# A change to a kernel

A Trainium2 kernel in raw Bass. Each change is traced through the code before it is run; then its result is given, and at the end why.

## The inputs

From the reference program:

~~~python
kernel_name = 'mk_macaron_d1_jaxref_r8_d8ef2b'
_drawn_inputs = setup_inputs
def setup_inputs(seed: int=0):
    np.random.seed(seed)
    _w = jnp.asarray
    def _L0_attn_setup():
        import jax, jax.numpy as jnp
        import numpy as np
        D_MODEL = 128
        N_HEADS = 16
        D_HEAD = D_MODEL // N_HEADS
        BATCH = 2
        SEQ = 256
        key = jax.random.key(seed)
        ks = jax.random.split(key, 5)
        s = 1.0 / np.sqrt(D_MODEL)
        return {'x': jax.random.normal(ks[0], (BATCH, SEQ, D_MODEL), dtype=jnp.float32), 'W_qkv': jax.random.normal(ks[1], (3 * D_MODEL, D_MODEL), dtype=jnp.float32) * s, 'b_qkv': jax.random.normal(ks[2], (3 * D_MODEL,), dtype=jnp.float32) * 0.01, 'W_out': jax.random.normal(ks[3], (D_MODEL, D_MODEL), dtype=jnp.float32) * s, 'b_out': jax.random.normal(ks[4], (D_MODEL,), dtype=jnp.float32) * 0.01}
    _L0_attn_in = _L0_attn_setup()
    def _L0_ffn_setup():
        import jax, jax.numpy as jnp
        import numpy as np
        B, S, D = (2, 256, 128)
        H, E, P, K = (8, 8, 128, 2)
        SCALE = 1.0 / np.sqrt(P)
        def _get_sel_gate(x, w, route_scale):
            logits = jnp.einsum('bsd,ed->bse', x, w).astype(jnp.float32)
            raw = logits.reshape(x.shape[0], x.shape[1], H, E)
            probs = jax.nn.sigmoid(raw)
            vals, idx = jax.lax.top_k(probs, K)
            vals = vals / jnp.clip(vals.sum(-1, keepdims=True), 1e-09)
            vals = vals * route_scale
            gate = (jax.nn.one_hot(idx, E, dtype=vals.dtype) * vals[..., None]).sum(-2)
            return gate
        key = jax.random.key(seed)
        ks = jax.random.split(key, 8)
        std = 1.0 / np.sqrt(D)
        return {'x': jax.random.normal(ks[0], (B, S, D), jnp.float32), 'q_w': jax.random.normal(ks[1], (H * P, D), jnp.float32) * std, 'k_w': jax.random.normal(ks[2], (H * P, D), jnp.float32) * std, 'v_w': jax.random.normal(ks[3], (H * E, D, P), jnp.float32) * std, 'o_w': jax.random.normal(ks[4], (H * E, P, D), jnp.float32) * (1.0 / np.sqrt(H * P)), 'sel_v_w': jax.random.normal(ks[5], (H * E, D), jnp.float32) * std, 'sel_o_w': jax.random.normal(ks[6], (H * E, D), jnp.float32) * std, 'route_scale': jnp.ones((1,), jnp.float32)}
    _L0_ffn_in = _L0_ffn_setup()
    _d = {'L0_attn_x': _L0_attn_in['x'], 'L0_attn_W_qkv': _L0_attn_in['W_qkv'], 'L0_attn_b_qkv': _L0_attn_in['b_qkv'], 'L0_attn_W_out': _L0_attn_in['W_out'], 'L0_attn_b_out': _L0_attn_in['b_out'], 'L0_ffn_q_w': _L0_ffn_in['q_w'], 'L0_ffn_k_w': _L0_ffn_in['k_w'], 'L0_ffn_v_w': _L0_ffn_in['v_w'], 'L0_ffn_o_w': _L0_ffn_in['o_w'], 'L0_ffn_sel_v_w': _L0_ffn_in['sel_v_w'], 'L0_ffn_sel_o_w': _L0_ffn_in['sel_o_w'], 'L0_ffn_route_scale': _L0_ffn_in['route_scale']}
    _x0 = _d['L0_attn_x']
    _d['L0_attn_x'] = jax.random.normal(jax.random.fold_in(jax.random.key(seed), 1), (4, 512, 128), dtype=_x0.dtype)
    del _x0
    return _d
def setup_inputs(seed=0):
    import zlib
    import numpy as np
    out = dict(_drawn_inputs(seed))
    spreads = {}
    factors = {'L0_attn_b_qkv': 5.929, 'L0_attn_b_out': 5.428}
    for name, (base, spread) in spreads.items():
        noise = np.random.default_rng([zlib.crc32(name.encode()), seed]).standard_normal(out[name].shape)
        drawn = base * np.exp(spread * noise) if base else spread * noise
        out[name] = jnp.asarray(drawn.astype(out[name].dtype))
    for name, factor in factors.items():
        out[name] = (out[name] * factor).astype(out[name].dtype)
    return out
~~~

## The kernel

This version passes the check below. Parts that the changes do not touch are left out, as marked.

~~~python
from contextlib import ExitStack
import numpy as np
import concourse.bass as bass
from concourse import mybir
F32 = mybir.dt.float32
F32R = mybir.dt.float32r
BF16 = mybir.dt.bfloat16
ALU = mybir.AluOpType
ACT = mybir.ActivationFunctionType
AX = mybir.AxisListType
B, S, D = 4, 512, 128
P = 128
QT = S // P
H, E = 8, 8
HE = H * E
G = 4
NH, DH = 16, 8
NG, GH = 4, 4
R = 32
LN_EPS = 1e-5
FFN_SCALE = 1.0 / float(np.sqrt(P))
MHA_SCALE = 1.0 / float(np.sqrt(DH))
HEADS = B * H
TILES = HEADS * QT
V_AHEAD, O_BEHIND = 3, 8
GU = QT * GH
MU = NG * GU
GROUPS = B * NG
STEPS = B * MU
LAG = 30
EARLY, LAST_SMALL = 6, 280
CLEAR_SLOT, INPUT_SLOT = 72, 102
FIRST_RANKS = ((0, 4), (4, 8), (8, 12), (12, 16), (16, 19), (19, 21))
FIRST_MHA, FIRST_AGAIN = B, 2 * B
AGAIN, TURN_AGAIN, LOGITS_AGAIN, RANK_AGAIN = 160, 172, 178, 190
STACK_HEADS = {26: ("stack", 0), 27: ("stack", 1), 28: ("constant", 0)}
STEPS_BESIDE = {125: 2, 126: 2, 127: 2, 128: 4, 129: 4, 130: 4, 131: 3, 132: 3, 133: 3, 134: 3}
SLOTS_BEHIND = (260, 266, 272, 278, 290, 294, 298, 302)
def score_bank_uses(f):
    uses = [("transposes", 0), ("logits", 0)] if f == 0 else []
    uses.append(("query", HEADS * f))
    for t in range(TILES):
        g, h, k = t // QT, t // QT % H, t % QT
        n = (HEADS * f + g) // H
        uses.append(("score", TILES * f + t))
        if k == 1 and g < HEADS - 1:
            uses.append(("query", HEADS * f + g + 1))
        if (h, k) == (1, 0) and not (f == 1 and g >= HEADS - H):
            uses.append(("transposes", 2 * B * f + g // H + 1))
        if (h, k) == (1, 2) and g < HEADS - H:
            uses.append(("logits", n + 1))
        if f == 0 and k == 2 and g in STACK_HEADS:
            uses.append(STACK_HEADS[g])
    return uses
def group_of(i, at):
    return (i - at) // GU if i >= at and (i - at) % GU == 0 and i - at < STEPS else None
def batch_of(i, at):
    return (i - at) // MU if i >= at and (i - at) % MU == 0 and i - at < STEPS else None
PUT_STACK, PUT_MAXIMA, TURN_OUT = (33, 40), GU + 6, GU + 5
PUT_VALUES, TURN_NEXT, TURN_OUTPUT, PUT_OUTPUT = 12, 29, MU + 13, MU + 17
MHA_END = STEPS + LAG + PUT_OUTPUT - MU + 2
def attention_uses(s):
    i, uses = s - LAG, []
    if s < STEPS:
        uses.append(("attention", s))
    if 0 <= i < STEPS:
        uses.append(("turned", i))
    for c in range(2):
        b = batch_of(s, PUT_STACK[c])
        if b is not None and b < B - 1:
            uses.append(("stack", 2 * (b + 1) + c))
    if group_of(s, PUT_MAXIMA) is not None:
        uses.append(("maxima", group_of(s, PUT_MAXIMA)))
    if group_of(i, TURN_OUT) is not None:
        uses.append(("out", group_of(i, TURN_OUT)))
    if batch_of(s, PUT_VALUES) is not None:
        uses.append(("values", batch_of(s, PUT_VALUES)))
    b = batch_of(s, TURN_NEXT)
    if b is not None and b < B - 1:
        uses.append(("transposes", FIRST_MHA + b + 1))
    if s == TURN_AGAIN:
        uses.append(("transposes", FIRST_AGAIN))
    if s == LOGITS_AGAIN:
        uses.append(("logits", B))
    if batch_of(i, TURN_OUTPUT) is not None:
        uses.append(("outT", batch_of(i, TURN_OUTPUT)))
    if batch_of(i, PUT_OUTPUT) is not None:
        uses.append(("output", batch_of(i, PUT_OUTPUT)))
    return uses
def ring(what, s):
    if what == "attention":
        return (0, 1) if s < EARLY else (4, 0, 1)
    if what == "turned":
        return 6, 2, 3
    return (5,) if s < LAST_SMALL else (2,)
def attention_banks():
    place, last = {}, {}
    for s in range(MHA_END):
        for use in attention_uses(s):
            banks = ring(use[0], s)
            at = min(banks, key=lambda b: (place[last[b]][2] if b in last else -1, banks.index(b)))
            place[use] = (at, last.get(at), len(place))
            last[at] = use
    return place, last
PLACE, LAST_USE = attention_banks()
USES = [score_bank_uses(f) for f in range(2)]
TURN = {use: at for f in range(2) for at, use in enumerate(USES[f])}
def schedule():
    order, s, t = [], 0, -V_AHEAD
    for at in range(-V_AHEAD, TILES + O_BEHIND):
        order.append((0, at))
        order += [(2, s + i) for i in range(STEPS_BESIDE.get(at, 0))]
        s += STEPS_BESIDE.get(at, 0)
    for at in range(s, MHA_END):
        order.append((2, at))
        if at in SLOTS_BEHIND:
            order.append((1, t))
            t += 1
    return order + [(1, at) for at in range(t, TILES + O_BEHIND)]
SCHEDULE = schedule()
class Chain:
    def __init__(self, eng, sem):
        self.eng, self.sem, self.done = eng, sem, 0
    def then(self, ins):
        ins.then_inc(self.sem, 1)
        self.done += 1
        return ins
    def settle(self):
        self.eng.wait_ge(self.sem, self.done)
    def link(self, ins):
        self.then(ins)
        self.settle()
def macaron_kernel(nc, x, W_qkv, b_qkv, W_out, b_out, q_w, k_w, v_w, o_w, sel_v_w, sel_o_w, route_scale, out):
    ctx = ExitStack()
    with ctx:
        def sb(name, shape, dt=F32, at=ctx):
            return at.enter_context(nc.sbuf_tensor(name, shape, dt))
        def sem(name):
            return ctx.enter_context(nc.semaphore(name))
        xs = sb("xs", [P, B * QT, D])
        wv = sb("wv", [P, 2, 2, E, P], F32R)
        wo = sb("wo", [P, 2, 2, E, D], F32R)
        mh = sb("mh", [P, 2, H, D], F32R)
        ident = sb("ident", [P, P])
        selT = sb("selT", [D, 2 * HE])
        wqs = sb("wqs", [D, 2, P], F32R)
        wks = sb("wks", [D, 2, P], F32R)
        wvT = sb("wvT", [D, NH * DH])
        woT = sb("woT", [NH * DH, D])
        bvb = sb("bvb", [P, NH * DH])
        bout = sb("bout", [1, D])
        bst = sb("bst", [P, 4])
        bvw = sb("bvw", [NH * DH, P])
        ones = sb("ones", [1, P])
        thr = sb("thr", [P, E])
        rsb = sb("rsb", [P, 2 * H])
        ph = sb("ph", [P, QT])
        eps = sb("eps", [P, QT])
        xn = sb("xn", [P, QT, D])
        gsum = sb("gsum", [P, QT * 2 * H])
        po = sb("po", [P, QT, HE])
        st = sb("st", [P, QT, 6])
        mv = sb("mv", [P, QT, 2])
        tick = sb("tick", [P, 1])
        ve = sb("ve", [P, QT])
        rstd = sb("rstd", [P, QT])
        xT = sb("xT", [D, 2, S])
        xhl = [sb(f"xhl{i}", [D, 2, S], F32R) for i in range(2)]
        gate = sb("gate", [P, 2, QT, 2 * HE])
        gn = sb("gn", [P, 2, QT, E])
        nmin = sb("nmin", [P, 2, QT])
        den = sb("den", [P, 2, QT])
        rden = sb("rden", [P, 2, QT])
        cnt = sb("cnt", [P, QT * 2 * H, E], BF16)
        cmp_ = sb("cmp", [P, QT * 2 * H, E], BF16)
        qhl = sb("qhl", [D, 2, 2, S], F32R)
        chl = sb("chl", [P, 2, 2, S], F32R)
        vsum = sb("vsum", [P, 2, P])
        vv = sb("vv", [P, 3, 2, QT, P], F32R)
        pp = sb("pp", [P, 2, S])
        vt = sb("vt", [P, 2, G * P])
        ot = sb("ot", [P, 2, G * D])
        turned = ExitStack()
        with turned:
            pt = sb("pt", [P, 2, 2, QT, S], F32R, turned)
            base = ExitStack()
            with base:
                qk = sb("qk", [P, NG, 2, S], F32R, base)
                qf = sb("qf", [P, 2, S], F32, base)
                qs = sb("qs", [P, 2, 2, S], F32R, base)
                mt = sb("mt", [P, S], F32, base)
                vext = sb("vext", [P, 2, QT, NH, R // 2], F32, base)
                mmax = sb("mmax", [P, 2, QT, GH], F32, base)
                mrow = sb("mrow", [P, QT, GH, R], F32R, base)
                oT = sb("oT", [P, S], F32, base)
                oN = sb("oN", [P, QT, NH, DH], F32, base)
                oO = sb("oO", [P, S], F32, base)
                mrd = sb("mrd", [P, QT, GH], F32, base)
            base = ExitStack()
            with base:
                wqf = sb("wqf", [D, P], F32, base)
                wkf = sb("wkf", [D, P], F32, base)
                rawv = sb("rawv", [P, 2, E, P], F32, base)
                rawo = sb("rawo", [P, 2, E, D], F32, base)
                qraw = sb("qraw", [P, H, D], F32, base)
                kraw = sb("kraw", [P, H, D], F32, base)
                wraw = sb("wraw", [P, 3, D], F32, base)
                woraw = sb("woraw", [P, D], F32, base)
                selraw = sb("selraw", [P, D], F32, base)
                braw = sb("braw", [1, 3 * D], F32, base)
                rsraw = sb("rsraw", [1, 1], F32, base)
                brow = sb("brow", [1, 4, P], F32, base)
        turned = ExitStack()
        with turned:
            pm = sb("pm", [P, 2 * GH, S], F32, turned)
        wv_split = nc.dram_tensor("wv_split", [H, P, 2 * E * P], F32, kind="Internal").ap()
        qk_rows = nc.dram_tensor("qk_rows", [2, 2, P, 4, S], F32, kind="Internal").ap()
        wo_split = nc.dram_tensor("wo_split", [H, P, 2 * E * D], F32, kind="Internal").ap()
        bank = [ctx.enter_context(nc.psum_tensor(f"bank{i}", [P, 512], F32)) for i in range(8)]
        gb = bank[0:4]
        sbk = bank[4:6]
        tb = bank[6]
        cb = bank[7]
        x_first = sem("x_first")
        x_rest = sem("x_rest")
        sel_in = sem("sel_in")
        heads_in = sem("heads_in")
# ... lines 228 to 232 left out
        act_own = sem("act_own")
# ... lines 234 to 237 left out
        mha_hi = sem("mha_hi")
        setup_copied = sem("setup_copied")
        route_copied = sem("route_copied")
        setup_rows = sem("setup_rows")
# ... lines 242 to 332 left out
        SMALL = 5 * 16
        def score_bank(use):
            return sbk[TURN[use] % 2]
        def place(use):
            return score_bank(use) if use in TURN else bank[PLACE[use][0]]
        def stored_twice(w, b):
            return w[:, b].rearrange("p s e d -> p (s e d)").bitcast(F32)
        block = ctx.enter_context(nc.Block())
        @block.sync
        def _(sp):
            def raw_values(j):
                sp.dma_start(rawv[:, j % 2], wv_v[:, j * E:(j + 1) * E, :]).then_inc(rawv_in[j % 2], 16)
            def raw_outputs(j):
                sp.dma_start(rawo[:, j % 2], wo_v[:, j * E:(j + 1) * E, :]).then_inc(rawo_in[j % 2], 16)
            def keep_values(j):
                if j < 2:
                    sp.wait_ge(wv_lo_first, j + 1)
                else:
                    sp.wait_ge(wv_lo, 2 * (j - 1))
                sp.dma_start(wv_split[j], stored_twice(wv, j % 2)).then_inc(wv_kept[j % 2], 16)
            def keep_outputs(j):
                sp.wait_ge(wo_lo, 2 * (j + 1))
                sp.dma_start(wo_split[j], stored_twice(wo, j % 2)).then_inc(wo_kept[j % 2], 16)
            def load_values(j):
                if j < H + 2:
                    sp.wait_ge(wv_kept[j % 2], 16 * H // 2)
                sp.wait_ge(v1_mm, QT * (j - 1))
                sp.dma_start(stored_twice(wv, j % 2), wv_split[j % H]).then_inc(wv_in[j % 2], 16)
            def load_outputs(j):
                if j < H + 2:
                    sp.wait_ge(wo_kept[j % 2], 16 * H // 2)
                sp.wait_ge(o1_mm, QT * (j - 1))
                sp.dma_start(stored_twice(wo, j % 2), wo_split[j % H]).then_inc(wo_in[j % 2], 16)
            def store(b):
                sp.wait_ge(o_fold, TILES + H * QT * (b + 1))
                sp.dma_start(out_v[:, b * QT:(b + 1) * QT, :], xs[:, b * QT:(b + 1) * QT, :]).then_inc(stored, 16)
            def keep_fixed_rows():
                sp.wait_ge(fixed_rows, 1)
                for i in range(2):
                    for c in range(2):
                        sp.dma_start(qk_rows[i, c, :, 3, :], qf[:, c, :]).then_inc(fixed_kept, 16)
# ... lines 374 to 393 left out
            def attention_rows(b):
                for c in range(2):
                    keep_rows(b, c)
                for g in range(NG):
                    load_rows(b, g)
# ... lines 399 to 431 left out
                if j == 27:
                    attention_rows(0)
                if j == HEADS - 1:
                    for b in range(1, B):
                        attention_rows(b)
                if j >= HEADS + H + 2 and j % H == 2:
                    store((j - HEADS) // H - 1)
            store(B - 1)
            sp.wait_ge(stored, 16 * B)
        @block.tensor
        def _(pe):
            mm, tr = nc.tensor.matmul, nc.tensor.transpose
            def split3(o, hi, lo, rhi, rlo):
                mm(o, hi, rhi, start=True, stop=False)
                mm(o, hi, rlo, start=False, stop=False)
                return mm(o, lo, rhi, start=False, stop=True)
            def prep_transpose(n, o):
                pe.wait_ge(xn_ready, n + 1)
                for k in range(QT):
                    last = tr(o[:, k * P:(k + 1) * P], xn[:, k, :], ident[:])
                last.then_inc(xt_mm, 1)
            def prep_logits(n, t, o):
                pe.wait_ge(xt_ready, t + 1)
                pe.wait_ge(x_hi, n + 1)
                for k in range(QT):
                    last = mm(o[:, k * P:(k + 1) * P], xT[:, t % 2, k * P:(k + 1) * P], selT[:], start=True, stop=True)
                last.then_inc(lg_mm, 1)
            pe.wait_ge(sel_in, 2 * 16)
            pe.wait_ge(ident_set, 1)
            tr(tb[:, 0:P], selraw[:], ident[:]).then_inc(tr_sel, 1)
            prep_transpose(0, score_bank(("transposes", 0)))
            pe.wait_ge(sel_ready, 1)
            prep_logits(0, 0, score_bank(("logits", 0)))
            pe.wait_ge(heads_in, 2 * 16)
            for h in range(H):
                last = mm(gb[2 + h // 4][:, (h % 4) * P:(h % 4 + 1) * P], qraw[:, h, :], kraw[:, h, :],
                          start=True, stop=True)
            last.then_inc(mh_mm, 1)
            pe.wait_ge(small_in, SMALL)
            tr(tb[:, P:2 * P], woraw[:], ident[:])
            for t in range(3):
                tr(cb[:, t * P:(t + 1) * P], wraw[:, t, :], ident[:])
            pe.wait_ge(ones_set, 1)
            pe.wait_ge(setup_rows, 1)
            for c in range(4):
                mm(cb[:, 3 * P + c:3 * P + c + 1], brow[0:1, c, :], ones[0:1, 0:1], start=True, stop=True)
            mm(tb[:, 3 * P:3 * P + 1], ones[0:1, :], rsraw[0:1, :], start=True, stop=True).then_inc(rows_mm, 1)
            def released(use):
                what, i = use
                if what == "attention":
                    pe.wait_ge(m_max, i + 1)
                elif what == "turned":
                    pe.wait_ge(m_exp, i + 1)
                elif what == "stack":
                    pe.wait_ge(qk_full, i + 1)
                elif what == "maxima":
                    pe.wait_ge(mt_copied, i + 1)
                elif what == "out":
                    pe.wait_ge(on_ready, i + 1)
                elif what == "values":
                    pe.wait_ge(vext_ready, i + 1)
                elif what == "transposes" and i == FIRST_AGAIN:
                    pe.wait_ge(x_hi, B + 1)
                elif what == "transposes":
                    pe.wait_ge(mx_hi, i - FIRST_MHA + 1)
                elif what == "logits":
                    pe.wait_ge(lg_exp, B + 1)
                elif what == "outT":
                    pe.wait_ge(ont_ready, i + 1)
                else:
                    pe.wait_ge(x_mha, i + 2)
            def stack(b, c):
                if c == 0:
                    pe.wait_ge(mx_lo, b + 1)
                w, xb = (wqs, wks)[c], xhl[b % 2]
                split3(place(("stack", 2 * b + c))[:], w[:, 0, :], w[:, 1, :], xb[:, 0, :], xb[:, 1, :])\
                    .then_inc(qk_mm, 1)
            def constant():
                o = place(("constant", 0))[:, 0:D]
                mm(o, bvw[:], woT[:], start=True, stop=False)
                mm(o, ones[0:1, :], bout[0:1, :], start=False, stop=True).then_inc(const_mm, 1)
            def ffn(f):
                def head(g):
                    return HEADS * f + g, (HEADS * f + g) // H, g % H
                def bank_free(use):
                    if TURN[use] < 2:
                        if f == 1:
                            released(LAST_USE[4 + TURN[use]])
                        return
                    what, i = USES[f][TURN[use] - 2]
                    if what == "score":
                        pe.wait_ge(s_exp, i + 1)
                    elif what == "query":
                        pe.wait_ge(q_lo, i + 1)
                    elif what == "logits":
                        pe.wait_ge(lg_exp, i + 1)
                    elif what == "stack":
                        pe.wait_ge(qk_full, i + 1)
                    elif what == "constant":
                        pe.wait_ge(const_ready, 1)
                    elif i == FIRST_MHA:
                        pe.wait_ge(mx_hi, 1)
                    else:
                        pe.wait_ge(xt_ready, i + 1)
                        pe.wait_ge(x_hi, i % B + B * f + 1)
                def attention_early(use):
                    bank_free(use)
                    if use[0] == "stack":
                        stack(use[1] // 2, use[1] % 2)
                    else:
                        constant()
                def query(g):
                    j, n, h = head(g)
                    if j == 0:
                        pe.wait_ge(mh_lo, 2)
                    if h == 0:
                        pe.wait_ge(prep_done, n + 1)
                    bank_free(("query", j))
                    split3(score_bank(("query", j))[:], mh[:, 0, h, :], mh[:, 1, h, :],
                           xhl[n % 2][:, 0, :], xhl[n % 2][:, 1, :]).then_inc(q_mm, 1)
                def score(i):
                    j, n, _ = head(i // QT)
                    u, k = QT * j + i % QT, i % QT
                    if k == 0:
                        pe.wait_ge(q_lo, j + 1)
                    bank_free(("score", u))
                    c = slice(k * P, (k + 1) * P)
                    split3(score_bank(("score", u))[:], qhl[:, j % 2, 0, c], qhl[:, j % 2, 1, c],
                           xhl[n % 2][:, 0, :], xhl[n % 2][:, 1, :]).then_inc(s_mm, 1)
                def values(i, half):
                    j, n, h = head(i // QT)
                    u, k = QT * j + i % QT, i % QT
                    c = slice(k * P, (k + 1) * P)
                    done, free = ((v0_mm, v_act), (v1_mm, v_dve))[half]
                    if k == 0 and half == 0:
                        if h == 0:
                            pe.wait_ge(prep_done, n + 1)
                        if j < 2:
                            pe.wait_ge(wv_lo_first, j + 1)
                        elif j < H:
                            pe.wait_ge(wv_lo, 2 * (j - 1))
                        else:
                            pe.wait_ge(wv_in[j % 2], 16 * ((j - H) // 2 + 1))
                    if u >= 1:
                        pe.wait_ge(free, u)
                    if u == TILES:
                        released(LAST_USE[half])
                    e = slice(half * G, (half + 1) * G)
                    split3(gb[half][:], xhl[n % 2][:, 0, c], xhl[n % 2][:, 1, c],
                           wv[:, j % 2, 0, e, :], wv[:, j % 2, 1, e, :]).then_inc(done, 1)
                def transposes(i):
                    u = TILES * f + i
                    pe.wait_ge(s_exp, u + 1)
                    if u == 0:
                        pe.wait_ge(route_copied, 1)
                    else:
                        pe.wait_ge(pt_dve, u)
                    if u == TILES:
                        released(LAST_USE[6])
                    for c in range(QT):
                        last = tr(tb[:, c * P:(c + 1) * P], pp[:, u % 2, c * P:(c + 1) * P], ident[:])
                    last.then_inc(t_mm, 1)
                def context(g, c):
                    j, _, _ = head(g)
                    if c == 0:
                        pe.wait_ge(pt_dve, QT * (j + 1))
                        if j >= 1:
                            pe.wait_ge(c_lo, j)
                        if j == HEADS:
                            pe.wait_ge(ot_ready, GROUPS)
                    pe.wait_ge(vv_lo, QT * j + c + 1)
                    w, p = vv[:, j % 3, :, c, :], pt[:, j % 2, :, c, :]
                    mm(cb[:], w[:, 0], p[:, 0], start=(c == 0), stop=False)
                    mm(cb[:], w[:, 0], p[:, 1], start=False, stop=False)
                    last = mm(cb[:], w[:, 1], p[:, 0], start=False, stop=(c == QT - 1))
                    if c == QT - 1:
                        last.then_inc(av_mm, 1)
                def outputs(i, half):
                    j, _, h = head(i // QT)
                    u, k = QT * j + i % QT, i % QT
                    c = slice(k * P, (k + 1) * P)
                    done, free = ((o0_mm, o_act), (o1_mm, o_dve))[half]
                    if k == 0 and half == 0:
                        pe.wait_ge(c_lo, j + 1)
                        if j < H:
                            pe.wait_ge(wo_lo, 2 * (j + 1))
                        else:
                            pe.wait_ge(wo_in[j % 2], 16 * ((j - H) // 2 + 1))
                    if u >= 1:
                        pe.wait_ge(free, u)
                    if u == TILES:
                        released(LAST_USE[2 + half])
                    e = slice(half * G, (half + 1) * G)
                    split3(gb[2 + half][:], chl[:, j % 2, 0, c], chl[:, j % 2, 1, c],
                           wo[:, j % 2, 0, e, :], wo[:, j % 2, 1, e, :]).then_inc(done, 1)
                def slot(t):
                    if t == -V_AHEAD:
                        query(0)
                    g, k = t // QT, t % QT
                    j, n, h = head(g)
                    running = 0 <= t < TILES
                    if t + V_AHEAD < TILES:
                        values(t + V_AHEAD, 0)
                    if running:
                        score(t)
                    if 0 <= t - 1 < TILES:
                        transposes(t - 1)
                    if t + V_AHEAD < TILES:
                        values(t + V_AHEAD, 1)
                    if running and k == 1 and g < HEADS - 1:
                        query(g + 1)
                    if running and (h, k) == (1, 0) and not (f == 1 and g >= HEADS - H):
                        use = ("transposes", 2 * B * f + g // H + 1)
                        bank_free(use)
                        prep_transpose(2 * B * f + g // H + 1, score_bank(use))
                    if running and (h, k) == (1, 2) and g < HEADS - H:
                        bank_free(("logits", n + 1))
                        prep_logits(n + 1, 2 * B * f + g // H + 1, score_bank(("logits", n + 1)))
                    if f == 0 and k == 2 and g in STACK_HEADS:
                        attention_early(STACK_HEADS[g])
                    if 0 <= t - O_BEHIND < TILES:
                        outputs(t - O_BEHIND, 0)
                        outputs(t - O_BEHIND, 1)
                    if 1 <= g <= HEADS:
                        context(g - 1, k)
                return slot
            def mha():
                first_free = {0: (v_act, TILES), 1: (v_dve, TILES), 2: (o_act, TILES), 3: (o_dve, TILES),
                              4: (s_exp, TILES), 5: (s_exp, TILES), 6: (pt_dve, TILES)}
                def free(use):
                    at, before, _ = PLACE[use]
                    if before is None:
                        pe.wait_ge(*first_free[at])
                    else:
                        released(before)
                def value_product(b):
                    use = ("values", b)
                    free(use)
                    o = place(use)
                    for k in range(QT):
                        last = mm(o[:, k * P:(k + 1) * P], xT[:, (FIRST_MHA + b) % 2, k * P:(k + 1) * P], wvT[:],
                                  start=True, stop=True)
                    last.then_inc(mv_mm, 1)
                def score(s):
                    G, k, j = s // GU, s // GH % QT, s % GH
                    if s % GU == 0:
                        pe.wait_ge(qk_in[G % NG], 32 * (G // NG + 1))
                    free(("attention", s))
                    r = slice(R * j, R * j + R)
                    mm(place(("attention", s))[:], qk[r, G % NG, 0, k * P:(k + 1) * P], qk[r, G % NG, 1, :],
                       start=True, stop=True).then_inc(ms_mm, 1)
                def maxima(G):
                    free(("maxima", G))
                    pe.wait_ge(m_split, G + 1)
                    o = place(("maxima", G))
                    for k in range(QT):
                        last = tr(o[:, k * P:(k + 1) * P],
                                  mrow[:, k, :, :].rearrange("p j r -> p (j r)").bitcast(F32), ident[:])
                    last.then_inc(m_tr, 1)
                def score_t(i):
                    G, c, j = i // GU, i // GH % QT, i % GH
                    if i % GU == 0:
                        pe.wait_ge(m_added, G + 1)
                    free(("turned", i))
                    r = slice(R * j, R * j + R)
                    mm(place(("turned", i))[:], qk[r, G % NG, 1, c * P:(c + 1) * P], qk[r, G % NG, 0, :],
                       start=True, stop=True).then_inc(mb_mm, 1)
                def context(a):
                    G, c = a // QT, a % QT
                    b, g = G // NG, G % NG
                    pe.wait_ge(m_exp, GH * (a + 1))
                    if c == 0 and g == 0:
                        pe.wait_ge(vext_ready, b + 1)
                    if c == 0 and G == 0:
                        pe.wait_ge(c_lo, HEADS)
                    elif c == 0:
                        pe.wait_ge(ot_ready, G)
                    for j in range(GH):
                        last = mm(cb[R * j:R * j + R // 2, :], vext[:, b % 2, c, GH * g + j, :],
                                  pm[:, (GH * a + j) % (2 * GH), :],
                                  start=(c == 0), stop=(c == QT - 1), skip_group_check=True)
                    last.then_inc(mav_mm, 1)
                def out_transposes(G):
                    free(("out", G))
                    pe.wait_ge(ot_ready, G + 1)
                    o = place(("out", G))
                    for k in range(QT):
                        last = tr(o[:, k * P:(k + 1) * P], oT[:, k * P:(k + 1) * P], ident[:])
                    last.then_inc(ott_mm, 1)
                def output_transposes(b):
                    free(("outT", b))
                    pe.wait_ge(on_ready, NG * (b + 1))
                    o = place(("outT", b))
                    for k in range(QT):
                        last = tr(o[:, k * P:(k + 1) * P], oN[:, k, :, :].rearrange("p h d -> p (h d)"), ident[:])
                    last.then_inc(ont_mm, 1)
                def output_product(b):
                    free(("output", b))
                    pe.wait_ge(ont_ready, b + 1)
                    o = place(("output", b))
                    for k in range(QT):
                        last = mm(o[:, k * P:(k + 1) * P], oO[:, k * P:(k + 1) * P], woT[:], start=True, stop=True)
                    last.then_inc(proj_mm, 1)
                def step(s):
                    i = s - LAG
                    if s < STEPS:
                        score(s)
                    if 0 <= i < STEPS:
                        score_t(i)
                    if i % GH == 2 and GH <= i < STEPS + GH:
                        context(i // GH - 1)
                    for c in range(2):
                        b = batch_of(s, PUT_STACK[c])
                        if b is not None and b < B - 1:
                            free(("stack", 2 * (b + 1) + c))
                            stack(b + 1, c)
                    if group_of(s, PUT_MAXIMA) is not None:
                        maxima(group_of(s, PUT_MAXIMA))
                    if group_of(i, TURN_OUT) is not None:
                        out_transposes(group_of(i, TURN_OUT))
                    if batch_of(s, PUT_VALUES) is not None:
                        value_product(batch_of(s, PUT_VALUES))
                    b = batch_of(s, TURN_NEXT)
                    if b is not None and b < B - 1:
                        use = ("transposes", FIRST_MHA + b + 1)
                        free(use)
                        prep_transpose(FIRST_MHA + b + 1, place(use))
                    if s == TURN_AGAIN:
                        use = ("transposes", FIRST_AGAIN)
                        free(use)
                        prep_transpose(FIRST_AGAIN, place(use))
                    if s == LOGITS_AGAIN:
                        free(("logits", B))
                        prep_logits(B, FIRST_AGAIN, place(("logits", B)))
                    if batch_of(i, TURN_OUTPUT) is not None:
                        output_transposes(batch_of(i, TURN_OUTPUT))
                    if batch_of(i, PUT_OUTPUT) is not None:
                        output_product(batch_of(i, PUT_OUTPUT))
                return step
            slots, step = (ffn(0), ffn(1)), mha()
            for phase, at in SCHEDULE:
                (step if phase == 2 else slots[phase])(at)
        @block.scalar
        def _(act):
            activation = nc.scalar.activation
            own = Chain(act, act_own)
            def prep(t, o, n=None):
                act.wait_ge(xt_mm, t + 1)
                activation(xT[:, t % 2, :], o[:], ACT.Copy).then_inc(xt_ready, 1)
                if n is not None:
                    activation(xhl[n % 2][:, 0, :], o[:], ACT.Copy).then_inc(x_hi, 1)
                else:
                    activation(xhl[t % 2][:, 0, :], o[:], ACT.Copy).then_inc(mx_hi, 1)
            def prep_exp(n, o):
                act.wait_ge(lg_mm, n + 1)
                activation(xn[:].rearrange("p t d -> p (t d)"), o[:], ACT.Exp, scale=-1.0).then_inc(lg_exp, 1)
            def split_values(j, e):
                act.wait_ge(rawv_in[j % 2], 16 * (j // 2 + 1))
                if j >= 2:
                    act.wait_ge(v1_mm, QT * (j - 1))
                    act.wait_ge(wv_kept[j % 2], 16 * (j // 2))
                activation(wv[:, j % 2, 0, e, :], rawv[:, j % 2, e, :], ACT.Copy).then_inc(wv_hi, 1)
            def split_outputs(j, e):
                act.wait_ge(rawo_in[j % 2], 16 * (j // 2 + 1))
                if j >= 2:
                    act.wait_ge(o1_mm, QT * (j - 1))
                    act.wait_ge(wo_kept[j % 2], 16 * (j // 2))
                activation(wo[:, j % 2, 0, e, :], rawo[:, j % 2, e, :], ACT.Copy).then_inc(wo_hi, 1)
            halves = (slice(0, G), slice(G, E))
            act.wait_ge(tr_sel, 1)
            activation(selT[:], tb[:, 0:P], ACT.Copy).then_inc(sel_ready, 1)
            prep(0, score_bank(("transposes", 0)), 0)
            split_values(0, slice(0, E))
            prep_exp(0, score_bank(("logits", 0)))
            act.wait_ge(mh_mm, 1)
            for h in range(2):
                activation(mh[:, 0, 4 * h:4 * h + 4, :], gb[2 + h][:].rearrange("p (h d) -> p h d", h=4), ACT.Copy,
                           scale=-FFN_SCALE).then_inc(mh_hi, 1)
            split_values(1, slice(0, E))
            act.wait_ge(rows_mm, 1)
            activation(woT[:], tb[:, P:2 * P], ACT.Copy)
            wh = cb[:, 0:3 * P].rearrange("p (h c) -> p h c", h=NH)
            activation(wqf[:].rearrange("p (h r) -> p h r", h=NH), wh[:, :, 0:DH], ACT.Copy, scale=MHA_SCALE)
            own.link(activation(wkf[:].rearrange("p (h r) -> p h r", h=NH), wh[:, :, DH:2 * DH], ACT.Copy))
            activation(wqs[:, 0], wqf[:], ACT.Copy)
            activation(wks[:, 0], wkf[:], ACT.Copy).then_inc(mha_hi, 1)
            activation(wvT[:].rearrange("p (h c) -> p h c", h=NH), wh[:, :, 2 * DH:3 * DH], ACT.Copy)
            activation(bst[:], cb[:, 3 * P:3 * P + 4], ACT.Copy)
            bv = cb[:, 3 * P + 2:3 * P + 3]
            activation(bvw[:], bv.to_broadcast([NH * DH, P]), ACT.Copy).then_inc(setup_copied, 1)
            def stack(b, c):
                act.wait_ge(qk_mm, 2 * b + c + 1)
                if b == 0:
                    act.wait_ge(fixed_kept, 64)
# ... lines 826 to 831 left out
            def constant():
                act.wait_ge(const_mm, 1)
                activation(bvb[:], place(("constant", 0))[:, 0:D], ACT.Copy).then_inc(const_ready, 1)
            def ffn(f):
                def head(g):
                    return HEADS * f + g, (HEADS * f + g) // H, g % H
                def query(g):
                    j, _, _ = head(g)
                    act.wait_ge(q_mm, j + 1)
                    activation(qhl[:, j % 2, 0, :], score_bank(("query", j))[:], ACT.Copy).then_inc(q_hi, 1)
                def context(g):
                    j, _, _ = head(g)
                    act.wait_ge(av_mm, j + 1)
                    activation(chl[:, j % 2, 0, :], cb[:], ACT.Copy).then_inc(c_hi, 1)
                def values(i):
                    j, n, h = head(i // QT)
# ... lines 848 to 857 left out
                def values_hi(i):
                    j, _, _ = head(i // QT)
                    u, k = QT * j + i % QT, i % QT
                    act.wait_ge(v_fold, u + 1)
                    activation(vv[:, j % 3, 0, k, :], vsum[:, u % 2, :], ACT.Copy).then_inc(vv_hi, 1)
# ... lines 863 to 892 left out
                def slot(t):
                    if t == -V_AHEAD:
                        query(0)
                    g, k = t // QT, t % QT
                    _, n, h = head(g)
                    running = 0 <= t < TILES
                    if k == 0 and 2 <= g < HEADS + 2:
                        context(g - 2)
                    if t + V_AHEAD < TILES:
                        values(t + V_AHEAD)
                    if 0 <= t + V_AHEAD - 1 < TILES:
                        values_hi(t + V_AHEAD - 1)
                    if 0 <= t - 1 < TILES:
                        copy_pt(t - 1)
                    if running:
                        softmax(t)
                    if running and k == 1 and g < HEADS - 1:
                        query(g + 1)
                    if running and (h, k) == (1, 0) and not (f == 1 and g >= HEADS - H):
                        o = score_bank(("transposes", 2 * B * f + g // H + 1))
                        if g < HEADS - H:
                            prep(2 * B * f + g // H + 1, o, n + 1)
                        else:
                            prep(FIRST_MHA, o)
                    if running and (h, k) == (1, 2) and g < HEADS - H:
                        prep_exp(n + 1, score_bank(("logits", n + 1)))
                    if f == 0 and k == 2 and g in STACK_HEADS:
                        what, i = STACK_HEADS[g]
                        if what == "stack":
                            stack(i // 2, i % 2)
                        else:
                            constant()
                    if f == 0 and k < 2 and 1 <= g <= H:
                        split_outputs(g - 1, halves[k])
                    if f == 0 and 1 <= k < 3 and 0 <= g < H - 2:
                        split_values(g + 2, halves[k - 1])
                    if 0 <= t - O_BEHIND < TILES:
                        outputs(t - O_BEHIND)
                return slot
            def mha():
# ... lines 933 to 941 left out
                def copy_maxima(G):
                    act.wait_ge(m_tr, G + 1)
                    if G >= 1:
                        act.wait_ge(m_added, G)
                    activation(mt[:], place(("maxima", G))[:], ACT.Copy).then_inc(mt_copied, 1)
# ... lines 947 to 953 left out
                def copy_out(G):
                    act.wait_ge(mav_mm, QT * (G + 1))
                    if G >= 1:
                        act.wait_ge(ott_mm, G)
                    activation(oT[:], cb[:], ACT.Copy).then_inc(ot_ready, 1)
                def copy_output(b):
                    act.wait_ge(ont_mm, b + 1)
                    if b >= 1:
                        act.wait_ge(proj_mm, b)
                    activation(oO[:], place(("outT", b))[:], ACT.Copy).then_inc(ont_ready, 1)
# ... lines 964 to 991 left out
        def _(dve):
            v = nc.vector
            own = Chain(dve, dve_own)
            M = QT * 2 * H
            pr = xn[:].rearrange("p t (g e) -> p (t g) e", e=E)
            def tile_statistics(nb, k):
                return v.bn_stats(st[:, k, :], xs[:, nb * QT + k, :])
            def aggregate():
                for k in range(QT):
                    last = v.bn_aggr(mv[:, k, :], st[:, k, :])
                last.then_inc(mv_ready, 1)
            def statistics(nb, done=0):
                for k in range(done, QT):
                    last = tile_statistics(nb, k)
                own.link(last)
                v.memset(tick[:], 0.0)
                aggregate()
# ... lines 1009 to 1016 left out
            def denominators(n):
                dve.wait_ge(lg_exp, n + 1)
                own.link(v.memset(cnt[:], 0.0))
                own.link(v.tensor_scalar_add(pr, pr, 1.0))
            def sigmoids(k):
                own.link(v.reciprocal(xn[:, k, :], xn[:, k, :]))
            def ranks(*distances):
                for k in distances:
                    own.link(v.tensor_tensor(cmp_[:, :, 0:E - k], pr[:, :, 0:E - k], pr[:, :, k:E], ALU.is_ge))
                    own.link(v.tensor_tensor(cnt[:, :, k:E], cnt[:, :, k:E], cmp_[:, :, 0:E - k], ALU.add))
                    own.link(v.tensor_tensor(cnt[:, :, 0:E - k], cnt[:, :, 0:E - k], cmp_[:, :, 0:E - k], ALU.subtract))
# ... lines 1028 to 1037 left out
            def mask_best():
                v.tensor_tensor(cmp_[:], cnt[:], thr[:].unsqueeze(1).to_broadcast([P, M, E]), ALU.is_lt)\
                    .then_inc(best_masked, 1)
# ... lines 1041 to 1048 left out
            def weights(n):
                v.tensor_tensor(gate[:, n % 2, :, :].rearrange("p t (g e) -> p (t g) e", e=E), pr,
                                gsum[:].unsqueeze(2).to_broadcast([P, M, E]), ALU.mult).then_inc(gates_in, 1)
            first_pr = (xn[:].rearrange("p t (s h e) -> p t s h e", s=2, e=E)[:, :, 0],
                        po[:].rearrange("p t (h e) -> p t h e", e=E))
            def side(tile, half):
                return tile[:].rearrange("p (t s h) e -> p t s h e", t=QT, s=2)[:, :, half]
# ... lines 1056 to 1064 left out
            def first_mask(half, done):
                v.tensor_tensor(side(cmp_, half), side(cnt, half),
                                thr[:].unsqueeze(1).unsqueeze(1).to_broadcast([P, QT, H, E]), ALU.is_lt).then_inc(done, 1)
# ... lines 1068 to 1077 left out
            def commit_x(n):
                dve.wait_ge(x_hi, n + 1)
                v.tensor_tensor(xhl[n % 2][:, 1, :], xT[:, n % 2, :], xhl[n % 2][:, 0, :].bitcast(F32), ALU.subtract)\
                    .then_inc(prep_done, 1)
            v.memset(ones[:], 1.0)
# ... lines 1083 to 1105 left out
            own.link(v.reciprocal(po[:], xn[:, :, HE:]))
            dve.wait_ge(setup_copied, 1)
            v.tensor_copy(rsb[:, 0:H], tb[:, 3 * P:3 * P + 1].to_broadcast([P, H]))
            own.link(v.tensor_scalar_mul(rsb[:, H:2 * H], tb[:, 3 * P:3 * P + 1].to_broadcast([P, H]), 0.5))
# ... lines 1110 to 1112 left out
            def split_values(j, half):
                e = slice(half * G, (half + 1) * G)
                dve.wait_ge(wv_hi, 2 * j - 2 + half + 1)
                v.tensor_tensor(wv[:, j % 2, 1, e, :], rawv[:, j % 2, e, :], wv[:, j % 2, 0, e, :].bitcast(F32),
                                ALU.subtract).then_inc(wv_lo, 1)
            def ffn(f):
                def head(g):
                    return HEADS * f + g, (HEADS * f + g) // H, g % H
                def query(g):
                    j, _, _ = head(g)
                    dve.wait_ge(q_hi, j + 1)
                    v.tensor_tensor(qhl[:, j % 2, 1, :], score_bank(("query", j))[:], qhl[:, j % 2, 0, :].bitcast(F32),
                                    ALU.subtract).then_inc(q_lo, 1)
                def context(g):
                    j, _, _ = head(g)
                    dve.wait_ge(c_hi, j + 1)
                    v.tensor_tensor(chl[:, j % 2, 1, :], cb[:], chl[:, j % 2, 0, :].bitcast(F32), ALU.subtract)\
                        .then_inc(c_lo, 1)
                def row_max(i):
                    j, _, _ = head(i // QT)
                    u, k = QT * j + i % QT, i % QT
                    dve.wait_ge(s_mm, u + 1)
                    v.tensor_reduce(nmin[:, j % 2, k:k + 1], score_bank(("score", u))[:], AX.X, ALU.min)\
                        .then_inc(s_min, 1)
# ... lines 1137 to 1166 left out
                def over_denominators(g):
                    j, _, _ = head(g)
                    dve.wait_ge(s_exp, QT * (j + 1))
                    v.reciprocal(rden[:, j % 2, :], den[:, j % 2, :]).then_inc(rden_ready, 1)
                def prepare_early(p):
                    if 12 <= p <= 22:
                        rank(2 * (p - 12))
# ... lines 1174 to 1219 left out
                def slot(t):
                    if t == -V_AHEAD:
                        query(0)
                    g, k = t // QT, t % QT
                    _, n, h = head(g)
                    running = 0 <= t < TILES
                    if k == 0 and 2 <= g < HEADS + 2:
                        context(g - 2)
                    if running:
                        row_max(t)
                    if k == 0 and 1 <= g <= HEADS:
                        over_denominators(g - 1)
                    if 0 <= t - 1 < TILES:
                        pt_rest(t - 1)
                    if t + V_AHEAD < TILES:
                        values(t + V_AHEAD)
                    if running and k == 1 and g < HEADS - 1:
                        query(g + 1)
                    if running and g < HEADS - H:
                        prepare_early(QT * h + k)
                    if 0 <= t - O_BEHIND < TILES:
                        outputs(t - O_BEHIND)
                    if f == 0 and 0 <= t < len(FIRST_RANKS):
                        for s in range(*FIRST_RANKS[t]):
                            first_rank(1, s)
                    if f == 0 and t == len(FIRST_RANKS) - 1:
                        first_mask(1, outputs_masked)
                    if f == 0 and t == len(FIRST_RANKS):
                        first_weights(1, outputs_picked, output_weights)
                    if f == 0 and k >= 2 and 0 <= g < H - 2:
                        split_values(g + 2, k - 2)
                    if running and not (f == 1 and g >= HEADS - H):
                        prepare(n + 1, 2 * B * f + g // H + 1, (g // H + 1) % B, QT * h + k, g < HEADS - H)
                return slot
            def mha():
                def row_max(s):
                    G = s // GU
# ... lines 1257 to 1337 left out
        def _(pool):
            g_ = nc.gpsimd
            own = Chain(pool, pool_own)
            def rstd_(n):
                pool.wait_ge(mv_ready, n + 1)
                own.link(g_.tensor_tensor(ve[:], mv[:, :, 1], eps[:], ALU.add))
                g_.tensor_tensor(rstd[:], ve[:], ph[:], ALU.pow).then_inc(rstd_ready, 1)
            def pick_best(n):
                pool.wait_ge(best_masked, n + 1)
                flat = xn[:].rearrange("p t d -> p (t d)")
                g_.tensor_tensor(flat, flat, cmp_[:].rearrange("p m e -> p (m e)"), ALU.mult).then_inc(best_picked, 1)
# ... lines 1349 to 1354 left out
            def split_values(j):
                pool.wait_ge(wv_hi, j + 1)
                g_.tensor_tensor(wv[:, j, 1, :, :], rawv[:, j, :, :], wv[:, j, 0, :, :].bitcast(F32), ALU.subtract)\
                    .then_inc(wv_lo_first, 1)
            split_values(0)
# ... lines 1360 to 1370 left out
            def pick_first(half, masked, picked):
                pool.wait_ge(masked, 1)
                p = (xn[:, :, 0:HE], po[:])[half].rearrange("p t (h e) -> p t h e", e=E)
                m = cmp_[:].rearrange("p (t s h) e -> p t s h e", t=QT, s=2)[:, :, half]
                g_.tensor_tensor(p, p, m, ALU.mult).then_inc(picked, 1)
            pick_first(0, best_masked, best_picked)
            def stack_rest(b, c):
                pool.wait_ge(qk_full, 2 * b + c + 1)
                g_.tensor_tensor(qs[:, c, 1, :], qf[:, c, :], qs[:, c, 0, :].bitcast(F32), ALU.subtract).then_inc(qk_rest, 1)
            def input_rest(b):
                pool.wait_ge(mx_hi, b + 1)
                g_.tensor_tensor(xhl[b % 2][:, 1, :], xT[:, b % 2, :], xhl[b % 2][:, 0, :].bitcast(F32), ALU.subtract)\
                    .then_inc(mx_lo, 1)
            def clear_attention():
                pool.wait_ge(setup_copied, 1)
                g_.memset(qf[:, 0, :], 0.0)
                g_.tensor_copy(qf[:, 1, :], bst[:, 3:4].to_broadcast([P, S])).then_inc(fixed_rows, 1)
# ... lines 1388 to 1392 left out
            def split_outputs(j, half):
                e = slice(half * G, (half + 1) * G)
                pool.wait_ge(wo_hi, 2 * j + half + 1)
                g_.tensor_tensor(wo[:, j % 2, 1, e, :], rawo[:, j % 2, e, :], wo[:, j % 2, 0, e, :].bitcast(F32),
                                 ALU.subtract).then_inc(wo_lo, 1)
            def ffn(f):
                def head(g):
                    return HEADS * f + g, (HEADS * f + g) // H, g % H
# ... lines 1401 to 1429 left out
                def slot(t):
                    g, k = t // QT, t % QT
                    _, n, h = head(g)
                    p = QT * h + k
                    running = 0 <= t < TILES
                    if 0 <= t + V_AHEAD - 1 < TILES:
                        values_rest(t + V_AHEAD - 1)
                    if f == 0 and t == len(FIRST_RANKS):
                        pick_first(1, outputs_masked, outputs_picked)
                    if k == (QT - 1 if f == 0 and g == 1 else 1) and 1 <= g <= HEADS:
                        output_gates(g - 1)
                    if f == 0 and k in (1, 2) and 1 <= g <= H:
                        split_outputs(g - 1, k - 1)
                    if t + V_AHEAD < TILES:
                        fold_values(t + V_AHEAD)
                    if 0 <= t - O_BEHIND < TILES:
                        fold_outputs(t - O_BEHIND)
                    if running and p == 1 and not (f == 1 and g >= HEADS - H):
                        rstd_(2 * B * f + g // H + 1)
                    if running and p == 23 and g < HEADS - H:
                        pick_best(n + 1)
                    if f == 0 and t == CLEAR_SLOT:
                        clear_attention()
                    if f == 0 and t == INPUT_SLOT:
                        input_rest(0)
                    if f == 0 and k == 3 and g in STACK_HEADS:
                        what, i = STACK_HEADS[g]
                        if what == "stack":
                            stack_rest(i // 2, i % 2)
                return slot
            def mha():
                def add_maxima(G):
                    pool.wait_ge(mt_copied, G + 1)
                    o = qk[:, G % NG, 0, :]
                    g_.tensor_tensor(o, o.bitcast(F32), mt[:], ALU.add).then_inc(m_added, 1)
# ... lines 1465 to 1502 left out
_INS = ["L0_attn_x", "L0_attn_W_qkv", "L0_attn_b_qkv", "L0_attn_W_out", "L0_attn_b_out", "L0_ffn_q_w", "L0_ffn_k_w",
        "L0_ffn_v_w", "L0_ffn_o_w", "L0_ffn_sel_v_w", "L0_ffn_sel_o_w", "L0_ffn_route_scale"]
def kernel(**inputs):
# ... lines 1506 to 1509 left out
    for name in _INS:
        a = np.ascontiguousarray(inputs[name])
        arrays[f"in_{name}"] = a
        args.append(nc.dram_tensor(f"in_{name}", a.shape, mybir.dt.from_np(a.dtype), kind="ExternalInput").ap())
    out = nc.dram_tensor("out_x", (B, S, D), F32, kind="ExternalOutput").ap()
# ... lines 1515 to 1518 left out
~~~

## The check

Each version is built for the chip and then run in the instruction-level simulator with its race detector on. The run must end, and the outputs must be finite and agree with the reference within bounds. A version can fail by a data race, a semaphore race, a deadlock, NaN or inf, wrong values, a read of memory that it has not written, or a refusal by the build. The simulator fills memory that was never written with NaN and refuses most reads of bytes that still belong to an earlier tile. The race detector takes semaphore waits and drains, with what follows from them, as order. Queue order serves between TensorE's matmuls and transposes, except in the row-tile case below; on another engine it does not order a compute instruction's write after an earlier compute instruction's read, whatever the distance. It also counts as data races, when nothing orders them, two engines on one PSUM bank and 32-partition quadrant, reads included; two matmuls from different row tiles of one tiling mode into one bank and quadrant; and two Pool instructions in which different Q7 cores both read or both write the same 16 partitions, the cores being counted from each operand's start partition. A wait on an engine's compute instruction covers its earlier compute instructions. Most reads of SBUF or PSUM bytes last written under another tensor's name are refused, padding included.

## Change 1, to the kernel above

~~~diff
--- before.py
+++ after.py
@@ -29,6 +29,7 @@
 STEPS = B * MU
 LAG = 30
 EARLY, LAST_SMALL = 6, 280
+IDLE_PRODUCTS = 44
 CLEAR_SLOT, INPUT_SLOT = 72, 102
 FIRST_RANKS = ((0, 4), (4, 8), (8, 12), (12, 16), (16, 19), (19, 21))
 FIRST_MHA, FIRST_AGAIN = B, 2 * B
@@ -624,9 +625,14 @@
                     e = slice(half * G, (half + 1) * G)
                     split3(gb[2 + half][:], chl[:, j % 2, 0, c], chl[:, j % 2, 1, c],
                            wo[:, j % 2, 0, e, :], wo[:, j % 2, 1, e, :]).then_inc(done, 1)
+                def keep_clock():
+                    for _ in range(IDLE_PRODUCTS):
+                        mm(cb[:], xhl[0][:, 0, 0:P], wv[:, 0, 0, 0:G, :], start=True, stop=True)
                 def slot(t):
                     if t == -V_AHEAD:
                         query(0)
+                    if f == 0 and t == 1 - V_AHEAD:
+                        keep_clock()
                     g, k = t // QT, t % QT
                     j, n, h = head(g)
                     running = 0 <= t < TILES
~~~

### Trace

1. The diff, hunk by hunk.
   - Hunk 1 adds the constant `IDLE_PRODUCTS = 44`.
   - Hunk 2 adds `keep_clock()`: 44 matmuls into `cb[:]` (bank 7, all 128 partitions, 512 fp32 columns) from `xhl[0][:, 0, 0:P]` and `wv[:, 0, 0, 0:G, :]`, with no wait and no increment. It is called at `f == 0 and t == 1 - V_AHEAD`, that is t = -2.

2. Place in the PE stream. `SCHEDULE` starts with (0, -3), (0, -2). Slot -3 runs `query(0)`, `values(0, 0)`, `values(0, 1)`. Since t is negative, there are no scores, transposes or contexts. Slot -2 then issues the 44 products before `values(1, 0)`. The call happens once.

3. Are the operands legal and written? The stationary operand is 128 F32R columns and the moving operand is 4·128 = 512, so the output is 2 KiB, exactly one bank. `xhl[0][:, 0, :]` is written by ACT and increments `x_hi`; `bank_free(("query", 0))` has TURN 2, looks back to `("transposes", 0)` and waits `pe.wait_ge(x_hi, i % B + B * f + 1)` = 1. `wv[:, 0, 0]` is written whole by ACT's `split_values(0, slice(0, E))`; Pool waits `wv_hi` 1, then raises `wv_lo_first`, which `values(0, 0)` awaits at 1. Both operands are ready.

4. Are they overwritten too early? ACT's `split_values(2, ...)` waits `act.wait_ge(v1_mm, QT * (j - 1))` = 4. The fourth `v1_mm` comes from `values(3, 1)` at slot 0, issued after the 44 products. The TensorE page of the Trainium skill says matmuls complete in program order, so that wait covers them. `xhl[0]` is also read by many later products of batch 0, so its reuse lies far later.

5. What does bank 7 hold at slot -2? Setup put live data there: `tr(cb[:, t * P:(t + 1) * P], wraw[:, t, :], ident[:])` for t = 0..2 fills columns 0–383, and four products fill 384–387; `rows_mm` follows. ACT waits `act.wait_ge(rows_mm, 1)` and reads the bank for `wqf`, `wkf`, `wvT`, `bst` and lastly `bvw`, whose `.then_inc(setup_copied, 1)` marks the end of those reads.

6. Which PE wait before slot -2 implies `setup_copied`? PE runs straight from the `rows_mm` product into `query(0)`. Its waits there:
   - `mh_lo` >= 2. The ACT copies it depends on, `mh_hi`, come before ACT's `rows_mm` wait.
   - `prep_done` >= 1. `commit_x` waits only `x_hi`, raised in `prep(0, ...)`, earlier still on ACT.
   - `xt_ready` 1 and `x_hi` 1, also from `prep(0, ...)`.
   - `wv_lo_first` >= 1: Pool after `wv_hi` 1, again before the cb reads.
   
   `values(0, ·)` takes no `free` wait, because u = 0 fails `if u >= 1`. None of these producers' printed inputs reaches the `bvw` copy.

7. Could a later wait have covered it? `values(1, 0)` waits `v_act` >= 1, from ACT's ffn after setup, but it stands after `keep_clock()` in slot -2. `transposes(0)` waits `route_copied` at slot 1; its increment is not printed. The original first user of `cb`, `context(0, 0)`, runs at slot 4 behind those waits. The new write comes ahead of them.

8. Could DVE program order supply the missing edge? `dve.wait_ge(setup_copied, 1)` is printed before the `rsb` copies. If the DVE instructions raising `mh_lo` or `prep_done` for batch 0 stood after it, PE would inherit the order. Their calls lie among left-out setup lines, so this cannot be closed; the printed dependencies need only `mh_hi` and `x_hi`.

9. Consequence of the missing edge: PE writes all of bank 7 while ACT still reads it, on all four quadrants. The PSUM page states that a TensorE write against a ScalarE read on one bank and quadrant collides. The overwritten columns would also corrupt `wqf`, `wkf`, `wvT`, `bst` and `bvw`.

10. Afterwards, `context(0, 0)` begins with `start=(c == 0)` on the same engine, so leftover products in `cb` do not accumulate into it. No semaphore count moves, so neither a deadlock nor a semaphore race arises.

11. Weighing: operands, sizes and later reuse hold. The deciding access is the first idle product's write to bank 7 against ACT's setup copies from `cb`; no printed PE wait orders it after `setup_copied`. The residual doubt is the unseen DVE order of step 8. The forecast is a data race on bank 7, met before any wrong value reaches an output.

Verdict before the run: it fails with a data race (chance of passing: 19 in 100).

### Result

The version failed with a data race.

~~~text
PsumBankConflict: PSUM bank conflict (core 0): PE WRITE(bank7) and the earlier Activation READ(bank7) both use PSUM bank 7, partitions 0-31, and nothing orders them: the earlier instruction is Activation instruction #11 and engine PE is only synchronized with Activation instructions through #7.
Prior Instruction I-10710 : ACT Activation out=[dt.float32@wkf_set:[[128, 128], [1, 128]]] in=[dt.float32@bank7_set+8:[[512, 128], [24, 16], [1, 8]], 0, 1, 0] func=ActivationFunctionType.Copy  update:S[act_own]++1
Current Instruction I-507 :  PE Matmult out=[dt.float32@bank7_set:[[512, 128], [1, 512]]] in=[dt.float32r@wv_set:[[4096, 128], [1, 512]], dt.float32r@xhl0_set:[[1024, 128], [1, 128]]] start_tensor_calc=True stop_tensor_calc=True tile_size=(128, 128) tile_position=(0, 0) 
~~~

## Trying a fix

Steps 6 and 9 found it: the PE WRITE(bank7) is the first product of `keep_clock()`, and the Activation READ(bank7) is instruction #11, the `wkf` copy, while PE is synchronized only through #7. The repair tried here orders the products after `setup_copied`.

~~~diff
--- before.py
+++ after.py
@@ -627,4 +627,5 @@
                            wo[:, j % 2, 0, e, :], wo[:, j % 2, 1, e, :]).then_inc(done, 1)
                 def keep_clock():
+                    pe.wait_ge(setup_copied, 1)
                     for _ in range(IDLE_PRODUCTS):
                         mm(cb[:], xhl[0][:, 0, 0:P], wv[:, 0, 0, 0:G, :], start=True, stop=True)
~~~

`setup_copied` rises on the `bvw` copy, the last printed ACT setup read of `cb`, so one wait covers the earlier copies too. That copy needs `rows_mm`, which PE issues before its slots, so no cycle appears. No count or space changes. The remaining risk is a reader of `cb` in left-out setup lines, or another fault behind the first; both look unlikely. Chance of passing: 90 in 100.

The patched version passed the check.

The run confirms that one wait removes the conflict, and that no left-out reader of `cb` and no second fault trips the check; the patched version was not run on a chip. The patch cures the fault and keeps all 44 products. It gives up only their overlap with ACT's setup copies: the first product, and what follows it on PE, now starts after the `bvw` copy. No other printed place needs mending.

## Why change 1 failed

The deciding rule is on the PSUM page of the Trainium skill and in the check: two engines on one bank and quadrant need an order, reads included.

In the kernel before the change the first new writer of `cb` is `context(0, 0)` in slot 4. Ahead of it, `score(0)` waits `q_lo` 1, which needs `q_hi` 1, raised by ACT after its setup copies.

On a chip (not run) an overlap raises `PSUM_COLLISION` and mostly returns wrong reads; a write landing first would destroy the setup values.

The trace in hindsight. Steps 5 to 7 decided it, and they hold: ACT's printed setup reads of `cb` end at `setup_copied`, and no printed PE wait before slot -2 leads back to ACT work behind its `rows_mm` wait.

Step 8 left open whether unseen DVE order supplied the edge. The message settles that: PE was ordered only after ACT instructions up to #7, the second `mh` copy, and ACT's setup reads of `cb` come later.

Step 7 relied on `v_act` and `route_copied`, whose increments are left out. The printed chain `q_hi`, `q_lo`, `score(0)` gives the later protection without them.

Step 9's corruption of `wqf` and the rest was not shown, since the check stopped at the conflict. The patched version's wait puts all those reads first.

To carry over. When matmuls are placed earlier than a PSUM bank's first regular use, find each other engine's last earlier access to the bank's quadrants that they write, read or write, and check that a TensorE wait ahead of them covers it, directly or through a chain of waits.
